# Rebalancing of a fused attention and MoE layer: warm-up matmuls on the tensor engine, later layer-norm statistics, prefix matmuls placed inside the pair loop, and the last expert's high-part split moved to the scalar engine

A Trainium2 kernel in raw Bass, reviewed for correctness before it was run.

## The reference

~~~python
import numpy as np
import jax
import jax.numpy as jnp
def _softmax(x, axis=-1):
    return jax.nn.softmax(x, axis=axis)
def _gelu(x):
    return jax.nn.gelu(x, approximate=True)
def _silu(x):
    return jax.nn.silu(x)
def _sigmoid(x):
    return jax.nn.sigmoid(x)
def _layernorm(x, axis=-1, eps=1e-05):
    m = jnp.mean(x, axis=axis, keepdims=True)
    v = jnp.var(x, axis=axis, keepdims=True)
    return (x - m) / jnp.sqrt(v + eps)
def _scatter_add(tgt, idx, src, axis=0):
    return tgt.at[idx].add(src)
def _segment_sum(src, seg, n):
    return jax.ops.segment_sum(src, seg, n)
kernel_name = 'mk_prb_d1_jaxref_r8_fafdae'
def setup_inputs(seed: int=0):
    np.random.seed(seed)
    _w = jnp.asarray
    def _L0_attn_setup():
        import jax, jax.numpy as jnp
        import numpy as np
        import math
        FEATURE_DIM = 16
        NUM_HEADS = 16
        HIDDEN = 128
        HEAD_DIM = HIDDEN // NUM_HEADS
        EPS = 1e-12
        IU, JU = np.triu_indices(FEATURE_DIM, 1)
        RD = math.sqrt(FEATURE_DIM)
        RRD = math.sqrt(RD)
        R2 = math.sqrt(2.0)
        def taylor_feature_map(x):
            x2 = x[..., :, None] * x[..., None, :]
            off = x2[..., IU, JU]
            diag = jnp.square(x)
            ones = jnp.ones_like(x[..., :1])
            return jnp.concatenate([ones, x / RRD, diag / (RD * R2), off / RD], axis=-1)
        key = jax.random.key(seed)
        k0, k1, k2, k3, k4 = jax.random.split(key, 5)
        b, t = (2, 64)
        s = 1.0 / math.sqrt(HIDDEN)
        return {'hidden_states': jax.random.normal(k0, (b, t, HIDDEN), jnp.float32), 'Wq': jax.random.normal(k1, (NUM_HEADS * FEATURE_DIM, HIDDEN), jnp.float32) * s, 'Wk': jax.random.normal(k2, (NUM_HEADS * FEATURE_DIM, HIDDEN), jnp.float32) * s, 'Wv': jax.random.normal(k3, (HIDDEN, HIDDEN), jnp.float32) * s, 'Wo': jax.random.normal(k4, (HIDDEN, HIDDEN), jnp.float32) * s}
    _L0_attn_in = _L0_attn_setup()
    def _L0_ffn_setup():
        import jax, jax.numpy as jnp
        import numpy as np
        B, F, D, H, E, K = (4, 256, 128, 256, 8, 2)
        key = jax.random.key(seed)
        ks = jax.random.split(key, 9)
        sc = lambda k, shape, fan_in: jax.random.normal(k, shape, jnp.float32) * fan_in ** (-0.5)
        return {'x': jax.random.normal(ks[0], (B, F, D), jnp.float32), 'rw1': sc(ks[1], (D, D), D), 'rb1': jnp.zeros((D,), jnp.float32), 'rw2': sc(ks[2], (D, E), D), 'rb2': jnp.zeros((E,), jnp.float32), 'ew1': sc(ks[3], (E, D, H), D), 'eb1': jnp.zeros((E, H), jnp.float32), 'ew2': sc(ks[4], (E, H, D), H), 'eb2': jnp.zeros((E, D), jnp.float32)}
    _L0_ffn_in = _L0_ffn_setup()
    _d = {'L0_attn_hidden_states': _L0_attn_in['hidden_states'], 'L0_attn_Wq': _L0_attn_in['Wq'], 'L0_attn_Wk': _L0_attn_in['Wk'], 'L0_attn_Wv': _L0_attn_in['Wv'], 'L0_attn_Wo': _L0_attn_in['Wo'], 'L0_ffn_rw1': _L0_ffn_in['rw1'], 'L0_ffn_rb1': _L0_ffn_in['rb1'], 'L0_ffn_rw2': _L0_ffn_in['rw2'], 'L0_ffn_rb2': _L0_ffn_in['rb2'], 'L0_ffn_ew1': _L0_ffn_in['ew1'], 'L0_ffn_eb1': _L0_ffn_in['eb1'], 'L0_ffn_ew2': _L0_ffn_in['ew2'], 'L0_ffn_eb2': _L0_ffn_in['eb2']}
    _x0 = _d['L0_attn_hidden_states']
    _d['L0_attn_hidden_states'] = jax.random.normal(jax.random.fold_in(jax.random.key(seed), 1), (8, 256, 128), dtype=_x0.dtype)
    del _x0
    return _d
def reference(L0_attn_hidden_states, L0_attn_Wq, L0_attn_Wk, L0_attn_Wv, L0_attn_Wo, L0_ffn_rw1, L0_ffn_rb1, L0_ffn_rw2, L0_ffn_rb2, L0_ffn_ew1, L0_ffn_eb1, L0_ffn_ew2, L0_ffn_eb2):
    def _L0_attn_ref(hidden_states, Wq, Wk, Wv, Wo):
        import jax, jax.numpy as jnp
        import numpy as np
        import math
        FEATURE_DIM = 16
        NUM_HEADS = 16
        HIDDEN = 128
        HEAD_DIM = HIDDEN // NUM_HEADS
        EPS = 1e-12
        IU, JU = np.triu_indices(FEATURE_DIM, 1)
        RD = math.sqrt(FEATURE_DIM)
        RRD = math.sqrt(RD)
        R2 = math.sqrt(2.0)
        def taylor_feature_map(x):
            x2 = x[..., :, None] * x[..., None, :]
            off = x2[..., IU, JU]
            diag = jnp.square(x)
            ones = jnp.ones_like(x[..., :1])
            return jnp.concatenate([ones, x / RRD, diag / (RD * R2), off / RD], axis=-1)
        b, t, _ = hidden_states.shape
        q = (hidden_states @ Wq.T).reshape(b, t, NUM_HEADS, FEATURE_DIM).transpose(0, 2, 1, 3)
        k = (hidden_states @ Wk.T).reshape(b, t, NUM_HEADS, FEATURE_DIM).transpose(0, 2, 1, 3)
        v = (hidden_states @ Wv.T).reshape(b, t, NUM_HEADS, HEAD_DIM).transpose(0, 2, 1, 3)
        q = taylor_feature_map(q)
        k = taylor_feature_map(k)
        kv = jnp.cumsum(k[..., None, :] * v[..., :, None], axis=2)
        y = jnp.einsum('bhtD,bhtdD->bhtd', q, kv)
        z = jnp.cumsum(k, axis=2)
        denom = jnp.sum(q * z, axis=-1, keepdims=True) + EPS
        y = y / denom
        y = y.transpose(0, 2, 1, 3).reshape(b, t, NUM_HEADS * HEAD_DIM)
        return y @ Wo.T
    def _L0_ffn_ref(x, rw1, rb1, rw2, rb2, ew1, eb1, ew2, eb2):
        import jax, jax.numpy as jnp
        import numpy as np
        B, F, D, H, E, K = (4, 256, 128, 256, 8, 2)
        b, f, d = x.shape
        t = x.reshape(b * f, d)
        logits = jax.nn.silu(t @ rw1 + rb1) @ rw2 + rb2
        vals, idx = jax.lax.top_k(logits, K)
        rows = jnp.arange(t.shape[0])[:, None]
        masked = jnp.full_like(logits, -jnp.inf).at[rows, idx].set(vals)
        w = jax.nn.softmax(masked, axis=1)
        eh = jax.nn.silu(jnp.einsum('td,edh->teh', t, ew1) + eb1[None])
        eo = jnp.einsum('teh,ehd->ted', eh, ew2) + eb2[None]
        y = t + jnp.einsum('te,ted->td', w, eo)
        return y.reshape(b, f, d)
    x = L0_attn_hidden_states
    xn = _layernorm(x, axis=-1)
    x = x + _L0_attn_ref(xn, L0_attn_Wq, L0_attn_Wk, L0_attn_Wv, L0_attn_Wo) + _L0_ffn_ref(xn, L0_ffn_rw1, L0_ffn_rb1, L0_ffn_rw2, L0_ffn_rb2, L0_ffn_ew1, L0_ffn_eb1, L0_ffn_ew2, L0_ffn_eb2)
    return x
_drawn_inputs = setup_inputs
def setup_inputs(seed=0):
    import zlib
    import numpy as np
    out = dict(_drawn_inputs(seed))
    spreads = {'L0_ffn_rb1': (0.0, 0.1),
     'L0_ffn_rb2': (0.0, 0.1),
     'L0_ffn_eb1': (0.0, 0.377),
     'L0_ffn_eb2': (0.0, 0.1)}
    factors = {}
    for name, (base, spread) in spreads.items():
        noise = np.random.default_rng([zlib.crc32(name.encode()), seed]).standard_normal(out[name].shape)
        drawn = base * np.exp(spread * noise) if base else spread * noise
        out[name] = jnp.asarray(drawn.astype(out[name].dtype))
    for name, factor in factors.items():
        out[name] = (out[name] * factor).astype(out[name].dtype)
    return out
~~~

## The kernel before

This version passed the check below.

Parts that the change does not touch are left out, as marked.

~~~python
import itertools
from contextlib import ExitStack
import concourse.bass as bass
from concourse import mybir
F32 = mybir.dt.float32
F32R = mybir.dt.float32r
BF16 = mybir.dt.bfloat16
I32 = mybir.dt.int32
U32 = mybir.dt.uint32
ALU = mybir.AluOpType
ACT = mybir.ActivationFunctionType
P = 128
RD = 4.0
EPS_LN = 1e-5
EPS_DEN = 1e-12
def fused_layer(nc, x, wqT, wkT, wvT, woT, rw1, rb1, rw2, rb2, ew1, eb1, ew2, eb2, out):
    B, TB, D = x.shape
    NT = TB // P
    TILES = B * NT
    FD = 16
    H = wqT.shape[1] // FD
    HD = D // H
    HD1 = HD + 1
    E, _, HID = ew1.shape
    NC = HID // P
    PAIRS = H // 2
    NG = H * FD // P
    Q_RUNS = ((0, 1, 2), (0, 1), (0,))
    K_RUNS = ((0,), (0,), (0, 1), (1, 2))
    KS = FD * 6
    STACK_DMAS = len(Q_RUNS) + len(K_RUNS)
    SW = TB + P
    VG = 32
    VROWS = NT * 4
    assert D == P and NT == 2 and PAIRS == E and NC == 2 and NG == 2
    x_v = x.rearrange("b (t p) d -> p (b t) d", p=P)
    out_v = out.rearrange("b (t p) d -> p (b t) d", p=P)
    parts_d = nc.dram_tensor("parts_scratch", (2, NG, 2, 3, P, TB), BF16, kind="Internal").ap()
    gate_d = nc.dram_tensor("gate_scratch", (2, E, TB), F32, kind="Internal").ap()
    with ExitStack() as ctx:
        def sb(name, shape, dt=F32):
            return ctx.enter_context(nc.sbuf_tensor(name, shape, dt))
        def bank(name, shape):
            return ctx.enter_context(nc.psum_tensor(name, shape, F32))
        def sem(name):
            return ctx.enter_context(nc.semaphore(name))
        ident = sb("ident", [P, P])
        silu_out = sb("silu_out", [P, 1])
        before = sb("before", [P, TB])
# ... lines 50 to 72 left out
        ew2_lo = sb("ew2_lo", [P, E * NC, D], F32R)
        x_all = sb("x_all", [P, TILES, D])
        stats = sb("stats", [P, TILES, 6])
        mv = sb("mv", [P, TILES, 2])
        var_eps = sb("var_eps", [P, TILES])
        rstd0 = sb("rstd0", [P, TILES])
        minus_half = sb("minus_half", [P, TILES])
        newton = sb("newton", [P, TILES])
        rstd = sb("rstd", [P, TILES])
        xn = sb("xn", [P, 2, NT, D])
        xT_hi = sb("xT_hi", [P, 2, TB], F32R)
# ... lines 84 to 98 left out
        yT = sb("yT", [P, TB])
        h_f = sb("h_f", [P, 2, NC, TB])
        weighed = sb("weighed", [P, 2, TB])
        h_hi = sb("h_hi", [P, 2, NC, TB], F32R)
        h_lo = sb("h_lo", [P, 2, NC, TB], F32R)
        lg = sb("lg", [P, NT, E])
# ... lines 105 to 113 left out
        rden = sb("rden", [P, VROWS * 2, 2])
        ps_s = bank("ps_s", [P, 2, 512])
        ps_h = bank("ps_h", [P, 2, 512])
        ps_o = bank("ps_o", [P, 512])
# ... lines 118 to 153 left out
        v_psum = sem("v_psum")
        v_ready = sem("v_ready")
        q_psum = sem("q_psum")
        part_h_done = sem("part_h_done")
        rest_done = sem("rest_done")
        part_m_done = sem("part_m_done")
        parts_ready = sem("parts_ready")
        parts_stored = [sem(f"parts_stored{g}") for g in range(NG)]
        stack_in = [sem(f"stack_in{g}") for g in range(NG)]
        s_psum = sem("s_psum")
        square_done = sem("square_done")
        mask_done = sem("mask_done")
        pv_done = sem("pv_done")
        h_psum = sem("h_psum")
        silu_done = sem("silu_done")
        h_hi_done = sem("h_hi_done")
        h_lo_done = sem("h_lo_done")
        o_psum = sem("o_psum")
        o_weighed = sem("o_weighed")
        o_added = sem("o_added")
        yn_ready = sem("yn_ready")
        num_psum = sem("num_psum")
        den_step = sem("den_step")
        y_ready = sem("y_ready")
        out_psum = sem("out_psum")
        sum_added = sem("sum_added")
        yT_psum = sem("yT_psum")
        yT_ready = sem("yT_ready")
        out_stored = sem("out_stored")
        ROUTE_STEPS = 9
        HALF = PAIRS // 2
        STATS_LATER = 3 * TILES // 4
        SMALL_DMAS = 3
        proj = [(wqk_hi[:, 0, :], wqk_lo[:, 0, :], wq_f[:, :]), (wqk_hi[:, 1, :], wqk_lo[:, 1, :], wk_f[:, :]),
                (rw1_hi[:, :], rw1_lo[:, :], rw1_f[:, :])]
        wv_pairs = wv_f[:, :].rearrange("p (g i d) -> p g i d", i=2, d=HD)
        proj += [(wv_hi[:, :, i * HD1:i * HD1 + HD], wv_lo[:, :, i * HD1:i * HD1 + HD], wv_pairs[:, :, i, :])
                 for i in range(2)]
        def for_batches(eng, batch):
            batch(0, 0, False, True)
            with eng.Fori(0, B // 2 - 1) as i:
                batch(i * 2 + 1, 1, True, True)
                batch(i * 2 + 2, 0, True, True)
            batch(B - 1, 1, True, False)
        def wait_used(eng, what, n):
            if not isinstance(n, int) or n > 0:
                eng.wait_ge(what, n)
        def qk_psum(b, g):
            return ps_y[:, :, :] if isinstance(b, int) and b == 0 and g == 1 else ps_q[:, :, :]
        block = ctx.enter_context(nc.Block())
        @block.sync
        def _(sp):
            sp.dma_start(x_all[:, 0:NT, :], x_v[:, 0:NT, :]).then_inc(first_x_in, 16)
            for n, (dst, src) in enumerate(((wq_f, wqT), (wk_f, wkT), (rw1_f, rw1), (wv_f, wvT))):
                sp.dma_start(dst[:, :], src).then_inc(proj_in[n], 16)
            for dst, src in ((rb1_c, rb1), (rw2_f, rw2), (rb2_b, rb2.to_broadcast([P, E]))):
                sp.dma_start(dst[:, :], src).then_inc(small_in, 16)
            sp.dma_start(x_all[:, NT:TILES, :], x_v[:, NT:TILES, :]).then_inc(other_x_in, 16)
            sp.dma_start(ew1_f[:, :, :], ew1.rearrange("e d h -> d e h")).then_inc(ew1_in, 16)
            for dst, src in ((eb1_c, eb1), (eb2_c, eb2), (wo_f, woT)):
                sp.dma_start(dst[:, :], src).then_inc(late_in, 16)
            def load_ew2(half):
                experts = slice(half * E // 2, (half + 1) * E // 2)
                sp.dma_start(ew2_f[:, NC * experts.start:NC * experts.stop, :],
                             ew2[experts, :, :].rearrange("e (c p) d -> p (e c) d", p=P)).then_inc(ew2_in[half], 16)
            def store_parts(b, r):
                for g in range(NG):
                    wait_used(sp, stack_in[g], b * (16 * STACK_DMAS))
                    sp.nop(nofuse=True)
                    sp.wait_ge(parts_ready, b * NG + (g + 1))
                    sp.nop(nofuse=True)
                    sp.dma_start(parts_d[r, g, :, :, :, :].rearrange("m s p t -> p (m s) t"),
                                 parts[:, g, :, :, :].rearrange("p m s t -> p (m s) t")).then_inc(parts_stored[g], 16)
            def load_stacks(b, r, used):
                for g in range(NG):
                    sp.wait_ge(parts_stored[g], (b + 1) * 16)
                    sp.nop(nofuse=True)
                    if g == 0:
                        wait_used(sp, s_psum, used)
                        sp.nop(nofuse=True)
                    for stack, m, runs in ((q_stack, 0, Q_RUNS), (k_stack, 1, K_RUNS)):
                        row = 0
# ... lines 236 to 241 left out
            def spread_gate(b, r, used):
                sp.wait_ge(gateT_ready, b + 1)
                sp.nop(nofuse=True)
                wait_used(sp, gate_in, b * 16)
                sp.nop(nofuse=True)
                sp.dma_start(gate_d[r, :, :], gateT[:, :]).then_inc(gate_stored, 16)
                sp.wait_ge(gate_stored, (b + 1) * 16)
                sp.nop(nofuse=True)
                wait_used(sp, o_weighed, used)
                sp.nop(nofuse=True)
                sp.dma_start(gate_b[:, r, :, :].rearrange("p e t -> p (e t)"),
                             gate_d[r:r + 1, :, :].rearrange("o e t -> o (e t)").to_broadcast([P, E * TB])
                             ).then_inc(gate_in, 16)
            def store(b):
                sp.wait_ge(sum_added, b + 2)
                sp.nop(nofuse=True)
                sp.dma_start(out_v[:, bass.ds(b * NT, NT), :], x_all[:, bass.ds(b * NT, NT), :]).then_inc(out_stored, 16)
            store_parts(0, 0)
# ... lines 260 to 262 left out
            spread_gate(0, 0, 0)
            def batch(b, r, has_last, has_next):
                if has_next:
                    store_parts(b + 1, 1 - r)
                    load_stacks(b + 1, 1 - r, b * PAIRS)
                    spread_gate(b + 1, 1 - r, b * E)
                if has_last:
                    store(b - 1)
            for_batches(sp, batch)
# ... lines 272 to 274 left out
        def _(pool):
            pool.memset(minus_half[:, :], -0.5).then_inc(const_step, 1)
            pool.memset(ident[:, :], 0.0).then_inc(const_step, 1)
            pool.memset(before[:, :], 1.0).then_inc(const_step, 1)
            pool.memset(den_row[:, :, :], 0.0).then_inc(const_step, 1)
            pool.wait_ge(const_step, 4)
            pool.affine_select(out=ident[:, :], in_=ident[:, :], compare_op=ALU.not_equal, fill=1.0,
                               base=0, pattern=[[-1, P]], channel_multiplier=1).then_inc(const_step, 1)
            pool.affine_select(out=before[:, 0:P], in_=before[:, 0:P], compare_op=ALU.is_ge, fill=0.0,
# ... lines 284 to 288 left out
            pool.iota(iota8[:, :], pattern=[[1, E]], base=0, channel_multiplier=0,
                      allow_small_or_imprecise_dtypes=True).then_inc(const_step, 1)
            def residual(b, r):
                pool.wait_ge(xn_ready, NT * (b + 1))
                pool.nop(nofuse=True)
                pool.tensor_tensor(x_all[:, bass.ds(b * NT, NT), :], x_all[:, bass.ds(b * NT, NT), :],
                                   xn[:, r, :, :], ALU.add).then_inc(residual_ready, 1)
            def part_l(b, g):
                pool.wait_ge(part_m_done, b * NG + (g + 1))
                pool.tensor_tensor(parts[:, g, :, 2, :], rest[:, g, :, :], parts[:, g, :, 1, :],
                                   ALU.subtract).then_inc(parts_ready, 1)
            def power(t0, t1, n):
                pool.wait_ge(var_done, n)
                pool.tensor_tensor(rstd0[:, t0:t1], var_eps[:, t0:t1], minus_half[:, t0:t1],
                                   ALU.pow).then_inc(pow_done, 1)
            def low_weights(e):
                pool.wait_ge(ew2_hi_done, e + 1)
                pool.tensor_tensor(ew2_lo[:, NC * e:NC * (e + 1), :], ew2_f[:, NC * e:NC * (e + 1), :],
                                   ew2_hi[:, NC * e:NC * (e + 1), :].bitcast(F32),
                                   ALU.subtract).then_inc(ew2_lo_done, 1)
            def mask(b, k):
                pool.wait_ge(square_done, b * PAIRS + (k + 1))
                pool.nop(nofuse=True)
                for j in range(2):
                    diag = w_att[:, k, j, :].rearrange("p (n q) -> p n q", q=P)[:, 0:3:2, :]
                    last = pool.affine_select(out=diag, in_=diag, compare_op=ALU.is_ge, fill=0.0, base=0,
                                              pattern=[[0, 2], [1, P]], channel_multiplier=-1)
                last.then_inc(mask_done, 1)
            def add_expert(b, r, e):
                pool.wait_ge(o_weighed, b * E + (e + 1))
                if e > 1:
                    pool.wait_ge(o_added, b * (E - 1) + (e - 1))
                pool.tensor_tensor(oT[:, r, :], oT[:, r, :], weighed[:, e % 2, :], ALU.add).then_inc(o_added, 1)
            power(0, NT, 1)
            for n, (hi, lo, w) in enumerate(proj):
                pool.wait_ge(w_hi_done, n + 1)
                pool.tensor_tensor(lo, w, hi.bitcast(F32), ALU.subtract).then_inc(w_lo_done, 1)
            power(NT, 2 * NT, 2)
            for e in range(E // 2):
                low_weights(e)
            power(2 * NT, STATS_LATER, 3)
            def batch(b, r, has_last, has_next):
                for k in range(PAIRS):
                    if has_next and k == 3:
                        part_l(b + 1, 1)
                    if not has_last and k == 6:
                        power(STATS_LATER, TILES, 3 + 2)
                    if not has_last and k < E // 2:
                        low_weights(E // 2 + k)
                    mask(b, k)
                    if k >= 3:
                        add_expert(b, r, k - 2)
                    elif has_last and k < 2:
                        add_expert(b - 1, 1 - r, E - 2 + k)
                    if has_next and k == 2:
                        part_l(b + 1, 0)
                    if k == 5:
                        residual(b, r)
            for_batches(pool, batch)
            add_expert(B - 1, 1, E - 2)
            add_expert(B - 1, 1, E - 1)
        @block.scalar
        def _(act):
            def split_proj(n):
                if n < len(proj_in):
                    act.wait_ge(proj_in[n], 16)
                if n == 3:
                    act.wait_ge(const_step, 9)
                act.activation(proj[n][0], proj[n][2], ACT.Copy).then_inc(w_hi_done, 1)
            def split_ew1(e):
                act.activation(ew1_hi[:, e, :], ew1_f[:, e, :], ACT.Copy).then_inc(ew1_hi_done, 1)
            def split_ew2(e):
                act.activation(ew2_hi[:, NC * e:NC * (e + 1), :], ew2_f[:, NC * e:NC * (e + 1), :],
                               ACT.Copy).then_inc(ew2_hi_done, 1)
            def xT(b, r):
                act.wait_ge(xT_psum, b + 1)
                act.activation(xT_hi[:, r, :], ps_t[:, 0:TB], ACT.Copy).then_inc(xT_hi_done, 1)
            def part_h(b, g):
                act.wait_ge(q_psum, b * NG + (g + 1))
                wait_used(act, parts_stored[g], b * 16)
                act.activation(parts[:, g, :, 0, :], qk_psum(b, g), ACT.Copy).then_inc(part_h_done, 1)
            def part_m(b, g):
                act.wait_ge(rest_done, b * NG + (g + 1))
                act.activation(parts[:, g, :, 1, :], rest[:, g, :, :], ACT.Copy).then_inc(part_m_done, 1)
            def r1(b, r):
                act.wait_ge(r1_psum, b + 1)
# ... lines 375 to 378 left out
            def gate_T(b):
                act.wait_ge(gateT_psum, b + 1)
                wait_used(act, gate_stored, b * 16)
                act.activation(gateT[:, :], ps_t[0:E, 0:TB], ACT.Copy).then_inc(gateT_ready, 1)
            act.wait_ge(const_step, 1)
            act.activation(silu_out[:, :], minus_half[:, 0:1], ACT.Silu)
# ... lines 385 to 389 left out
            split_proj(4)
            part_h(0, 0)
            part_m(0, 0)
            part_h(0, 1)
            part_m(0, 1)
            act.wait_ge(small_in, 16 * SMALL_DMAS)
            r1(0, 0)
            act.wait_ge(ew1_in, 16)
            split_ew1(0)
            split_ew1(1)
            tanh(0)
            for e in range(2, E):
                split_ew1(e)
            act.wait_ge(ew2_in[0], 16)
            for e in range(E // 2):
                split_ew2(e)
            gate_T(0)
            act.wait_ge(late_in, 16 * 3)
            def square(b, k):
                act.wait_ge(s_psum, b * PAIRS + (k + 1))
                if k % HALF == 0:
                    wait_used(act, pv_done, b * 2 - 1 + k // HALF)
                act.activation(w_att[:, k, :, :], ps_s[:, :, 0:SW], ACT.Square, bias=1.0,
                               scale=1.0 / RD).then_inc(square_done, 1)
            def silu(b, e):
                act.wait_ge(h_psum, b * E + (e + 1))
                wait_used(act, h_lo_done, b * E + max(e - 1, 0))
                for c in range(NC):
                    last = act.activation(h_f[:, e % 2, c, :], ps_h[:, e % 2, c * TB:(c + 1) * TB], ACT.Silu,
                                          bias=eb1_c[:, e * NC + c:e * NC + c + 1])
                last.then_inc(silu_done, 1)
            def leave(b):
                act.wait_ge(pv_done, b * 2 + 2)
                wait_used(act, num_psum, b)
                act.activation(yn[:, :, :], ps_y[:, :, :], ACT.Copy).then_inc(yn_ready, 1)
            def y_T(b):
                act.wait_ge(yT_psum, b + 1)
                wait_used(act, out_psum, b)
                act.activation(yT[:, :], ps_q[:, 0, :], ACT.Copy).then_inc(yT_ready, 1)
            def batch(b, r, has_last, has_next):
                for k in range(PAIRS):
                    if has_next and k in (2, 3):
                        part_m(b + 1, k - 2)
                    square(b, k)
                    silu(b, k)
                    if not has_last and k < E // 2:
                        if k == 0:
                            act.wait_ge(ew2_in[1], 16)
                        split_ew2(E // 2 + k)
                    if has_next:
                        if k == 0:
                            xT(b + 1, 1 - r)
                        if k in (1, 2):
                            part_h(b + 1, k - 1)
                        if k == 1:
                            r1(b + 1, 1 - r)
                        if k == 3:
                            tanh(b + 1)
                        if k == 5:
                            gate_T(b + 1)
                    if has_last:
                        if k == 1:
                            leave(b - 1)
# ... lines 453 to 458 left out
        def _(dve):
            ln_steps = itertools.count(1)
            def ordered(instruction):
                instruction.then_inc(ln_step, 1)
                dve.wait_ge(ln_step, next(ln_steps))
            def variance(t0, t1):
                for t in range(t0, t1):
                    last = dve.bn_stats(stats[:, t, :], x_all[:, t, :])
# ... lines 467 to 484 left out
            dve.wait_ge(first_x_in, 16)
            variance(0, NT)
            deviation(0, NT, 1)
            normalise(0, 0)
# ... lines 489 to 501 left out
            def route_choose(b):
# ... lines 503 to 507 left out
                dve.wait_ge(lg_read, b + 1)
                dve.nop(nofuse=True)
                for t in range(NT):
                    dve.max(top[:, t, :], lg[:, t, :]).then_inc(route_step, 1)
# ... lines 512 to 536 left out
                dve.tensor_tensor(v_b[:, r, :, :, HD1:2 * HD1].rearrange("p t g d -> p (t g) d"),
                                  ps_t[:, :].rearrange("p (n c) -> p n c", c=VG)[:, :, HD1:2 * HD1],
                                  den_row[:, 0:1, HD1:2 * HD1].to_broadcast([P, NT * 8, HD1]), ALU.add)
                dve.tensor_tensor(v_pad[:, r, :, :, :].rearrange("p t g c -> p t (g c)"),
                                  ps_t[:, :].rearrange("p (t c) -> p t c", t=NT),
                                  den_row[:, :, :].rearrange("p g c -> p (g c)").unsqueeze(1).to_broadcast([P, NT, 8 * VG]),
                                  ALU.add).then_inc(v_ready, 1)
            xT(0, 0)
            dve.wait_ge(const_step, 11)
            for g in range(NG):
                qk_rest(0, g)
                dve.wait_ge(part_m_done, g + 1)
                dve.tensor_tensor(parts[:, g, :, 2, :], rest[:, g, :, :], parts[:, g, :, 1, :],
                                  ALU.subtract).then_inc(parts_ready, 1)
            dve.wait_ge(small_in, 16 * SMALL_DMAS)
            dve.wait_ge(other_x_in, 16)
            route_choose(0)
            split_ew1(0)
            variance(NT, 2 * NT)
            route_weigh(0, 0)
            v(0, 0)
            split_ew1(1)
            deviation(NT, 2 * NT, 2)
            for e in range(2, E):
                split_ew1(e)
            variance(2 * NT, STATS_LATER)
            dve.wait_ge(late_in, 16 * 3)
            dve.nop(nofuse=True).then_inc(sum_added, 1)
            def split_h(b, e):
                dve.wait_ge(silu_done, b * E + (e + 1))
                wait_used(dve, o_psum, b * E + max(e - 1, 0))
                dve.tensor_copy(h_hi[:, e % 2, :, :], h_f[:, e % 2, :, :]).then_inc(h_hi_done, 1)
                dve.wait_ge(h_hi_done, b * E + (e + 1))
                dve.tensor_tensor(h_lo[:, e % 2, :, :], h_f[:, e % 2, :, :], h_hi[:, e % 2, :, :].bitcast(F32),
                                  ALU.subtract).then_inc(h_lo_done, 1)
            def weigh(b, r, e):
                if e == 0:
                    dve.wait_ge(gate_in, (b + 1) * 16)
                    dst = oT[:, r, :]
                else:
                    dst = weighed[:, e % 2, :]
                    if e > 2:
                        dve.wait_ge(o_added, b * (E - 1) + (e - 2))
                    else:
                        wait_used(dve, o_added, b * (E - 1))
                dve.wait_ge(o_psum, b * E + (e + 1))
                dve.scalar_tensor_tensor(out=dst, in0=ps_o[:, 0:TB], scalar=eb2_c[:, e:e + 1],
                                         in1=gate_b[:, r, e, :], op0=ALU.add, op1=ALU.mult).then_inc(o_weighed, 1)
            def divide(b):
                dve.wait_ge(num_psum, b + 1)
                num = ps_q[:, :, :].rearrange("p t (g c) -> p (t g) c", c=VG)[:, :, 0:2 * HD1].rearrange(
                    "p g (i d) -> p g i d", d=HD1)
                dve.tensor_scalar(den[:, :, :], num[:, :, :, HD], 2 * EPS_DEN, None, ALU.add).then_inc(den_step, 1)
                dve.wait_ge(den_step, b * 2 + 1)
                dve.reciprocal(rden[:, :, :], den[:, :, :]).then_inc(den_step, 1)
                dve.wait_ge(den_step, b * 2 + 2)
                dve.tensor_tensor(y[:, :, :].rearrange("p t (g i d) -> p (t g) i d", i=2, d=HD), num[:, :, :, 0:HD],
                                  rden[:, :, :].unsqueeze(3).to_broadcast([P, VROWS * 2, 2, HD]),
                                  ALU.mult).then_inc(y_ready, 1)
            def add_out(b):
                dve.wait_ge(out_psum, b + 1)
                dve.wait_ge(residual_ready, b + 1)
                dve.nop(nofuse=True)
                res = x_all[:, bass.ds(b * NT, NT), :]
                dve.tensor_tensor(res, ps_t[:, 0:TB].rearrange("p (t d) -> p t d", d=D), res,
                                  ALU.add).then_inc(sum_added, 1)
            def batch(b, r, has_last, has_next):
                for k in range(PAIRS):
                    if has_next and k == 0:
                        wait_used(dve, residual_ready, b)
                        wait_used(dve, xT_psum, b)
                        normalise(b + 1, 1 - r)
                    if k > 0:
                        split_h(b, k - 1)
                    elif has_last:
                        split_h(b - 1, E - 1)
                    if k > 1:
                        weigh(b, r, k - 2)
                    elif has_last:
                        weigh(b - 1, 1 - r, E - 2 + k)
                    if not has_last:
                        if k in (4, 5):
                            n = (TILES - STATS_LATER) // 2
                            variance(STATS_LATER + (k - 4) * n, STATS_LATER + (k - 3) * n)
                        if k == 7:
                            deviation(2 * NT, TILES, 4)
                    if has_next:
                        if k == 0:
                            xT(b + 1, 1 - r)
                        if k in (1, 2):
                            qk_rest(b + 1, k - 1)
                        if k == 3:
                            route_choose(b + 1)
                        if k == 4:
                            route_weigh(b + 1, 1 - r)
                            v(b + 1, 1 - r)
                    if has_last:
                        if k == 4:
                            divide(b - 1)
                        if k == 7:
                            add_out(b - 1)
            for_batches(dve, batch)
            split_h(B - 1, E - 1)
            weigh(B - 1, 1, E - 2)
            divide(B - 1)
            weigh(B - 1, 1, E - 1)
            add_out(B - 1)
        @block.tensor
        def _(pe):
            def mm3(dst, lhs, rhs, start=True, stop=True, **kw):
                pe.matmul(dst, lhs[0], rhs[0], start=start, stop=False, **kw)
                pe.matmul(dst, lhs[0], rhs[1], start=False, stop=False, **kw)
                return pe.matmul(dst, lhs[1], rhs[0], start=False, stop=stop, **kw)
            def xT_of(r, cols=slice(0, TB)):
                return xT_hi[:, r, cols], xT_lo[:, r, cols]
            def xT(b, r):
                pe.wait_ge(xn_ready, NT * (b + 1))
                wait_used(pe, sum_added, b - 1)
                wait_used(pe, gateT_ready, b)
                for t in range(NT):
                    last = pe.transpose(ps_t[:, t * P:(t + 1) * P], xn[:, r, t, :], ident[:, :])
                last.then_inc(xT_psum, 1)
            def r1(b, r):
                mm3(ps_t[:, 0:TB], (rw1_hi[:, :], rw1_lo[:, :]), xT_of(r)).then_inc(r1_psum, 1)
            def logits(b, r):
                pe.wait_ge(r1_ready, b + 1)
                for t in range(NT):
                    last = pe.matmul(ps_t[:, t * E:(t + 1) * E], r1T[:, r, t * P:(t + 1) * P], rw2_f[:, :],
                                     start=True, stop=True)
                last.then_inc(lg_psum, 1)
            def v(b, r):
                pe.wait_ge(lg_read, b + 1)
                w = [s[:, :, :].rearrange("p g c -> p (g c)") for s in (wv_hi, wv_lo)]
                for t in range(NT):
                    last = mm3(ps_t[:, t * TB:(t + 1) * TB], xT_of(r, slice(t * P, (t + 1) * P)), w)
                last.then_inc(v_psum, 1)
            def gate_T(b, r):
                pe.wait_ge(v_ready, b + 1)
                pe.wait_ge(gate_ready, b + 1)
                for t in range(NT):
                    last = pe.transpose(ps_t[0:E, t * P:(t + 1) * P], gate[:, r, t, :], ident[:, :])
                last.then_inc(gateT_psum, 1)
            def qk(b, r, g):
                if g == 0:
                    pe.wait_ge(xT_lo_done, b + 1)
# ... lines 682 to 687 left out
            def scores(b, r, k):
                wait_used(pe, square_done, b * PAIRS + k)
                for j in range(2):
                    h = 2 * k + j
                    pe.matmul(ps_s[:, j, 0:TB], k_stack[:, r, h, 0:P], q_stack[:, r, h, :], start=True, stop=True)
                    last = pe.matmul(ps_s[:, j, TB:SW], k_stack[:, r, h, P:TB], q_stack[:, r, h, P:TB],
                                     start=True, stop=True)
                last.then_inc(s_psum, 1)
            def prefix_v(b, r):
                wait_used(pe, yn_ready, b)
                for a in range(2):
                    va = [v_pad[:, r, t, 4 * a:4 * (a + 1), :].rearrange("p g c -> p (g c)") for t in range(NT)]
                    pe.matmul(ps_y[:, a, :], va[0], before[:, :], start=(a == 0), stop=False, skip_group_check=True)
                    pe.matmul(ps_y[:, a, P:TB], va[1], before[:, 0:P], start=False, stop=False, skip_group_check=True)
            def weigh_v(b, r, half):
                pe.wait_ge(mask_done, b * PAIRS + HALF * (half + 1))
                for j in range(2):
                    for t, cols in ((0, slice(0, TB)), (1, slice(TB, SW))):
                        for g in range(HALF):
# ... lines 707 to 712 left out
                            last = pe.matmul(dst, w, w_att[:, k, j, cols], start=False,
                                             stop=(half == 1 and j == 1 and t == 1), skip_group_check=True)
                last.then_inc(pv_done, 1)
            def hidden(b, r, e):
                wait_used(pe, silu_done, b * E + max(e - 1, 0))
                for c in range(NC):
                    w = [s[:, e, c * P:(c + 1) * P] for s in (ew1_hi, ew1_lo)]
                    last = mm3(ps_h[:, e % 2, c * TB:(c + 1) * TB], w, xT_of(r))
                last.then_inc(h_psum, 1)
            def expert_out(b, e):
                pe.wait_ge(h_lo_done, b * E + (e + 1))
                wait_used(pe, o_weighed, b * E + e)
                for c in range(NC):
                    w = [s[:, e * NC + c, :] for s in (ew2_hi, ew2_lo)]
                    last = mm3(ps_o[:, 0:TB], w, (h_hi[:, e % 2, c, :], h_lo[:, e % 2, c, :]),
                               start=(c == 0), stop=(c == NC - 1))
                last.then_inc(o_psum, 1)
            def num_T(b):
                pe.wait_ge(yn_ready, b + 1)
                pe.wait_ge(rest_done, b_groups(b))
                for t in range(NT):
                    for a in range(2):
                        last = pe.transpose(ps_q[:, t, a * P:(a + 1) * P], yn[:, a, t * P:(t + 1) * P], ident[:, :])
                last.then_inc(num_psum, 1)
            def b_groups(b):
                return min(NG * (b + 3), NG * B) if isinstance(b, int) else NG * (b + 3)
            def sum_out(b, r, last_batch):
                pe.wait_ge(o_added, (b + 1) * (E - 1))
                pe.wait_ge(yT_ready, b + 1)
                if not last_batch:
                    pe.wait_ge(gateT_ready, b + 3)
                for t in range(NT):
                    pe.matmul(ps_t[:, t * D:(t + 1) * D], oT[:, r, t * P:(t + 1) * P], ident[:, :],
                              start=True, stop=False)
                    last = pe.matmul(ps_t[:, t * D:(t + 1) * D], yT[:, t * P:(t + 1) * P], wo_f[:, :],
                                     start=False, stop=True)
                last.then_inc(out_psum, 1)
            def y_T(b):
                pe.wait_ge(y_ready, b + 1)
                for t in range(NT):
                    last = pe.transpose(ps_q[:, 0, t * P:(t + 1) * P], y[:, t, :], ident[:, :])
                last.then_inc(yT_psum, 1)
            pe.wait_ge(const_step, 6)
            xT(0, 0)
            pe.wait_ge(w_lo_done, 2)
            for g in range(NG):
                qk(0, 0, g)
            pe.wait_ge(w_lo_done, 3)
            r1(0, 0)
            pe.wait_ge(small_in, 16 * SMALL_DMAS)
            logits(0, 0)
            pe.wait_ge(w_lo_done, 5)
            v(0, 0)
            gate_T(0, 0)
            def batch(b, r, has_last, has_next):
                if not has_last:
                    prefix_v(b, r)
                    pe.wait_ge(ew1_lo_done, 1)
                    hidden(b, r, 0)
                for k in range(PAIRS):
                    if k % HALF == 0:
                        pe.wait_ge(stack_in[k // HALF], (b + 1) * (16 * STACK_DMAS))
                    scores(b, r, k)
                    if k > 1:
                        if not has_last:
                            pe.wait_ge(ew2_lo_done, k - 1)
                        expert_out(b, k - 2)
                    elif has_last:
                        expert_out(b - 1, E - 2 + k)
                    if has_last or k > 0:
                        if not has_last:
                            pe.wait_ge(ew1_lo_done, k + 1)
                        hidden(b, r, k)
                    if has_last:
                        if k == 3:
                            num_T(b - 1)
                        if k == 5:
                            y_T(b - 1)
                    if has_last and k == 3:
                        prefix_v(b, r)
                    if k == 4:
                        weigh_v(b, r, 0)
                    if has_next:
                        if k == 0:
                            xT(b + 1, 1 - r)
                        if k in (1, 2):
                            qk(b + 1, 1 - r, k - 1)
                    if has_last and k == 1:
                        weigh_v(b - 1, 1 - r, 1)
                    if has_next:
                        if k == 1:
                            r1(b + 1, 1 - r)
                        if k == 2:
                            logits(b + 1, 1 - r)
                        if k == 3:
                            v(b + 1, 1 - r)
                        if k == 5:
                            gate_T(b + 1, 1 - r)
                    if has_last and k == 6:
                        sum_out(b - 1, 1 - r, not has_next)
            for_batches(pe, batch)
            expert_out(B - 1, E - 2)
            weigh_v(B - 1, 1, 1)
            expert_out(B - 1, E - 1)
            num_T(B - 1)
            y_T(B - 1)
            sum_out(B - 1, 1, True)
def kernel(**inputs):
    import numpy as np
    import concourse.bacc as bacc
    from concourse.bass_utils import run_bass_kernel_spmd
    g = {k: np.asarray(v) for k, v in inputs.items()}
    A, M = "L0_attn_", "L0_ffn_"
    E, _, HID = g[M + "ew1"].shape
# ... lines 827 to 839 left out
    for name, a in laid.items():
        arrays[name] = np.ascontiguousarray(a)
        args.append(nc.dram_tensor(name, a.shape, mybir.dt.from_np(a.dtype), kind="ExternalInput").ap())
    args.append(nc.dram_tensor("out", laid["x"].shape, F32, kind="ExternalOutput").ap())
# ... lines 844 to 847 left out
~~~

## The change

The change shortens the prologue and takes work off the vector engine. Half of the layer-norm statistics are deferred into the first batch, in four slices at k = 2 to 5. Dummy identity matmuls keep the tensor engine's clock up while it waits in the prologue, and every batch now issues its prefix matmuls at k = 3. The scalar engine, which has just produced the last expert's SiLU, also writes that expert's float32r high part, so the vector engine only has to subtract.

~~~diff
--- before.py
+++ after.py
@@ -181,9 +181,9 @@
         yT_ready = sem("yT_ready")
         out_stored = sem("out_stored")
         ROUTE_STEPS = 9
         HALF = PAIRS // 2
-        STATS_LATER = 3 * TILES // 4
+        STATS_LATER = TILES // 2
         SMALL_DMAS = 3
         proj = [(wqk_hi[:, 0, :], wqk_lo[:, 0, :], wq_f[:, :]), (wqk_hi[:, 1, :], wqk_lo[:, 1, :], wk_f[:, :]),
                 (rw1_hi[:, :], rw1_lo[:, :], rw1_f[:, :])]
         wv_pairs = wv_f[:, :].rearrange("p (g i d) -> p g i d", i=2, d=HD)
@@ -331,9 +331,9 @@
                 for k in range(PAIRS):
                     if has_next and k == 3:
                         part_l(b + 1, 1)
                     if not has_last and k == 6:
-                        power(STATS_LATER, TILES, 3 + 2)
+                        power(STATS_LATER, TILES, 3 + 4)
                     if not has_last and k < E // 2:
                         low_weights(E // 2 + k)
                     mask(b, k)
                     if k >= 3:
@@ -417,8 +417,12 @@
                 for c in range(NC):
                     last = act.activation(h_f[:, e % 2, c, :], ps_h[:, e % 2, c * TB:(c + 1) * TB], ACT.Silu,
                                           bias=eb1_c[:, e * NC + c:e * NC + c + 1])
                 last.then_inc(silu_done, 1)
+                if e == E - 1:
+                    act.wait_ge(silu_done, b * E + (e + 1))
+                    act.wait_ge(o_psum, b * E + (e - 1))
+                    act.activation(h_hi[:, e % 2, :, :], h_f[:, e % 2, :, :], ACT.Copy).then_inc(h_hi_done, 1)
             def leave(b):
                 act.wait_ge(pv_done, b * 2 + 2)
                 wait_used(act, num_psum, b)
                 act.activation(yn[:, :, :], ps_y[:, :, :], ACT.Copy).then_inc(yn_ready, 1)
@@ -564,9 +568,10 @@
             dve.nop(nofuse=True).then_inc(sum_added, 1)
             def split_h(b, e):
                 dve.wait_ge(silu_done, b * E + (e + 1))
                 wait_used(dve, o_psum, b * E + max(e - 1, 0))
-                dve.tensor_copy(h_hi[:, e % 2, :, :], h_f[:, e % 2, :, :]).then_inc(h_hi_done, 1)
+                if e < E - 1:
+                    dve.tensor_copy(h_hi[:, e % 2, :, :], h_f[:, e % 2, :, :]).then_inc(h_hi_done, 1)
                 dve.wait_ge(h_hi_done, b * E + (e + 1))
                 dve.tensor_tensor(h_lo[:, e % 2, :, :], h_f[:, e % 2, :, :], h_hi[:, e % 2, :, :].bitcast(F32),
                                   ALU.subtract).then_inc(h_lo_done, 1)
             def weigh(b, r, e):
@@ -614,11 +619,11 @@
                         weigh(b, r, k - 2)
                     elif has_last:
                         weigh(b - 1, 1 - r, E - 2 + k)
                     if not has_last:
-                        if k in (4, 5):
-                            n = (TILES - STATS_LATER) // 2
-                            variance(STATS_LATER + (k - 4) * n, STATS_LATER + (k - 3) * n)
+                        if k in (2, 3, 4, 5):
+                            n = (TILES - STATS_LATER) // 4
+                            variance(STATS_LATER + (k - 2) * n, STATS_LATER + (k - 1) * n)
                         if k == 7:
                             deviation(2 * NT, TILES, 4)
                     if has_next:
                         if k == 0:
@@ -646,8 +651,11 @@
             def mm3(dst, lhs, rhs, start=True, stop=True, **kw):
                 pe.matmul(dst, lhs[0], rhs[0], start=start, stop=False, **kw)
                 pe.matmul(dst, lhs[0], rhs[1], start=False, stop=False, **kw)
                 return pe.matmul(dst, lhs[1], rhs[0], start=False, stop=stop, **kw)
+            def warm_up(n):
+                for _ in range(n):
+                    pe.matmul(ps_s[:, 0, 0:P], ident[:, :], ident[:, :], start=True, stop=True)
             def xT_of(r, cols=slice(0, TB)):
                 return xT_hi[:, r, cols], xT_lo[:, r, cols]
             def xT(b, r):
                 pe.wait_ge(xn_ready, NT * (b + 1))
@@ -752,22 +760,24 @@
                 for t in range(NT):
                     last = pe.transpose(ps_q[:, 0, t * P:(t + 1) * P], y[:, t, :], ident[:, :])
                 last.then_inc(yT_psum, 1)
             pe.wait_ge(const_step, 6)
+            warm_up(18)
             xT(0, 0)
             pe.wait_ge(w_lo_done, 2)
             for g in range(NG):
                 qk(0, 0, g)
             pe.wait_ge(w_lo_done, 3)
             r1(0, 0)
+            warm_up(24)
             pe.wait_ge(small_in, 16 * SMALL_DMAS)
             logits(0, 0)
             pe.wait_ge(w_lo_done, 5)
             v(0, 0)
+            warm_up(16)
             gate_T(0, 0)
             def batch(b, r, has_last, has_next):
                 if not has_last:
-                    prefix_v(b, r)
                     pe.wait_ge(ew1_lo_done, 1)
                     hidden(b, r, 0)
                 for k in range(PAIRS):
                     if k % HALF == 0:
@@ -787,9 +797,9 @@
                         if k == 3:
                             num_T(b - 1)
                         if k == 5:
                             y_T(b - 1)
-                    if has_last and k == 3:
+                    if k == 3:
                         prefix_v(b, r)
                     if k == 4:
                         weigh_v(b, r, 0)
                     if has_next:
~~~

## The check

The check is the build for the chip, then a run in the instruction-level simulator with its race detector on. The run must end, and the outputs must be finite and agree with the reference within bounds. The ways it can end:

A. it passes
B. a data race: two accesses to the same memory (SBUF, PSUM or DRAM) that nothing orders, a PSUM bank conflict among them
C. a semaphore race: a wait that different increments can meet, or an increment or clear that is not ordered with a wait and can change what the wait sees
D. deadlock or hang: instructions wait on each other for ever, whether the build finds the cycle, the simulator stops, or the run times out
E. NaN or inf turns up in an output or on the way
F. wrong values: finite, but they differ from the reference by more than the check allows
G. a read of memory that was never written or still holds another tile's data, or an access out of bounds
H. the build refuses the kernel: no space, an operand or instruction that the hardware rules do not allow, or a check of the builder such as low-precision accumulation
I. the chip stops the program with an error

## The review, before the run

Sizes: B = 8, TILES = 16, E = PAIRS = 8, HALF = 4.

**Statistics: safe.** `variance` raises `var_done` for tiles 0-2, 2-4 and 4-8 (count 3). The four slices 8-10, 10-12, 12-14 and 14-16 bring it to 7. `power(STATS_LATER, TILES, 3 + 4)` waits for 7, and it is still the fourth `pow_done`, as `deviation(2 * NT, TILES, 4)` needs. Pool waits at k = 6 and the vector engine finishes at k = 5, as before. Pool's `residual(0)` touches only tiles 0 and 1.

**Warm-up: safe.** `ident` is covered by `pe.wait_ge(const_step, 6)`, the same wait `xT` relies on. The output `ps_s[:, 0, 0:P]` stays inside one bank. Nobody reads it before `scores(0, 0)` overwrites it with `start=True` from the same in-order engine. The fp32 identity matmul already appears in `sum_out`.

**`prefix_v` at k = 3: safe.** It still precedes `weigh_v(b, r, 0)` at k = 4. In batch 0 it is later on the tensor engine than before, so the earlier readers of `ps_y` and the `v_ready` wait in `gate_T(0, 0)` still come first. Later batches already ran it there.

**Last expert's data: safe.** The scalar engine writes `h_hi[:, 1]` after `o_psum >= 8b+6`, so expert 5 has finished reading that slot. `h_lo_done >= 8b+6` shows that the vector engine's subtract for expert 5 is done too. `silu_done >= 8b+8` covers its own `h_f`. `h_f[:, 1]` is rewritten only after batch b's `h_lo_done` reaches 8b+8.

**No deadlock there.** `expert_out(b, 5)` precedes `hidden(b, r, 7)` on the tensor engine, so the `h_psum` wait already implies the `o_psum` wait. ACT.Copy into float32r is already used for the weights.

**`h_hi_done`: least trusted.** It used to have one incrementer. Now the vector engine raises it for experts 0 to 6 and the scalar engine for expert 7. The vector engine's wait counts on a fixed order: `dve.wait_ge(h_hi_done, b * E + (e + 1))`.

Take e = 6, with the semaphore at 8b+6 after expert 5. The vector engine issues `tensor_copy` for expert 6 and waits for 8b+7 before the subtract reads `h_hi[:, 0]`. If the scalar engine's expert-7 copy increments first, that wait is met while expert 6's copy may still be in flight.

What could order expert 7's copy after expert 6's copy:
- `silu(b, 7)` waits `h_lo_done >= 8b + max(e-1, 0)` = 8b+6. That covers expert 5 only.
- `h_psum >= 8b+8` comes from `hidden(b, r, 7)`, which waits `silu_done >= 8b+6`.
- `o_psum >= 8b+6` comes from `expert_out(b, 5)`. It needs `h_lo_done >= 8b+6` and `o_weighed >= 8b+5`, that is `weigh(b, r, 4)`. The vector engine runs that at k = 6, before `split_h(b, 6)` at k = 7.
- `s_psum >= 8b+8` needs only `square_done`.
- `sum_out(b-1)` at k = 6 and `gate_T(b+1)` at k = 5 reach back to vector work at k = 4 or earlier.

None of these passes through `split_h(b, 6)`. Two unordered increments can meet the wait for 8b+7, and the scalar increment is unordered with that wait. This already holds in batch 0. The Trainium skill's VectorE page says a same-engine read after write needs a semaphore, so the wait matters.

In normal timing the vector copy wins: expert 7 still needs a square, two SiLU passes and its copy. Values would then be right, but a detector that works on ordering should object. `parts_ready` also has two incrementers, but there `rest_done` and `part_m_done` chain the vector engine's increments ahead of Pool's. No such chain exists here. A separate semaphore for the scalar engine's copy, or a scalar wait on `h_lo_done >= 8b+7`, would close it.

Chances: A 11%, B 8%, C 75%, D 2%, E 0.5%, F 1.5%, G 0.5%, H 1%, I 0.5%.

Forecast: C

## The result

The version failed with a semaphore race.

~~~text
SemaphoreRace: Activation (I-813) increments semaphore 154:h_hi_done from 7 to 8 and is not ordered after DVE (I-1334)'s wait for it >= 7, which can be met by DVE (I-1332) (incremented it to 7) and also by this update: on hardware the wait may pass after either.
~~~

## The repair

A later version passed the same check. Against the failing version:

~~~diff
--- before.py
+++ after.py
@@ -161,18 +161,19 @@
         parts_stored = [sem(f"parts_stored{g}") for g in range(NG)]
         stack_in = [sem(f"stack_in{g}") for g in range(NG)]
         s_psum = sem("s_psum")
         square_done = sem("square_done")
         mask_done = sem("mask_done")
         pv_done = sem("pv_done")
         h_psum = sem("h_psum")
         silu_done = sem("silu_done")
         h_hi_done = sem("h_hi_done")
+        last_h_hi_done = sem("last_h_hi_done")
         h_lo_done = sem("h_lo_done")
         o_psum = sem("o_psum")
         o_weighed = sem("o_weighed")
         o_added = sem("o_added")
         yn_ready = sem("yn_ready")
         num_psum = sem("num_psum")
         den_step = sem("den_step")
         y_ready = sem("y_ready")
         out_psum = sem("out_psum")
@@ -415,19 +416,19 @@
                 act.wait_ge(h_psum, b * E + (e + 1))
                 wait_used(act, h_lo_done, b * E + max(e - 1, 0))
                 for c in range(NC):
                     last = act.activation(h_f[:, e % 2, c, :], ps_h[:, e % 2, c * TB:(c + 1) * TB], ACT.Silu,
                                           bias=eb1_c[:, e * NC + c:e * NC + c + 1])
                 last.then_inc(silu_done, 1)
                 if e == E - 1:
                     act.wait_ge(silu_done, b * E + (e + 1))
                     act.wait_ge(o_psum, b * E + (e - 1))
-                    act.activation(h_hi[:, e % 2, :, :], h_f[:, e % 2, :, :], ACT.Copy).then_inc(h_hi_done, 1)
+                    act.activation(h_hi[:, e % 2, :, :], h_f[:, e % 2, :, :], ACT.Copy).then_inc(last_h_hi_done, 1)
             def leave(b):
                 act.wait_ge(pv_done, b * 2 + 2)
                 wait_used(act, num_psum, b)
                 act.activation(yn[:, :, :], ps_y[:, :, :], ACT.Copy).then_inc(yn_ready, 1)
             def y_T(b):
                 act.wait_ge(yT_psum, b + 1)
                 wait_used(act, out_psum, b)
                 act.activation(yT[:, :], ps_q[:, 0, :], ACT.Copy).then_inc(yT_ready, 1)
             def batch(b, r, has_last, has_next):
@@ -565,19 +566,21 @@
                 split_ew1(e)
             variance(2 * NT, STATS_LATER)
             dve.wait_ge(late_in, 16 * 3)
             dve.nop(nofuse=True).then_inc(sum_added, 1)
             def split_h(b, e):
                 dve.wait_ge(silu_done, b * E + (e + 1))
                 wait_used(dve, o_psum, b * E + max(e - 1, 0))
                 if e < E - 1:
                     dve.tensor_copy(h_hi[:, e % 2, :, :], h_f[:, e % 2, :, :]).then_inc(h_hi_done, 1)
-                dve.wait_ge(h_hi_done, b * E + (e + 1))
+                    dve.wait_ge(h_hi_done, b * (E - 1) + (e + 1))
+                else:
+                    dve.wait_ge(last_h_hi_done, b + 1)
                 dve.tensor_tensor(h_lo[:, e % 2, :, :], h_f[:, e % 2, :, :], h_hi[:, e % 2, :, :].bitcast(F32),
                                   ALU.subtract).then_inc(h_lo_done, 1)
             def weigh(b, r, e):
                 if e == 0:
                     dve.wait_ge(gate_in, (b + 1) * 16)
                     dst = oT[:, r, :]
                 else:
                     dst = weighed[:, e % 2, :]
                     if e > 2:
~~~

## Which parts matter

Each of these was run through the same check:

- only the part of the repair at lines 170 to 170 (from `h_lo_done = sem("h_lo_done")`) of the failing version: failed with a semaphore race, as before
- the repair without its part at lines 424 to 424 (from `act.activation(h_hi[:, e % 2, :, :], h_f[:, e % 2, :, :], ACT.Copy).th`) of the failing version: failed with a semaphore race, as before
- the repair without its part at lines 574 to 574 (from `dve.wait_ge(h_hi_done, b * E + (e + 1))`) of the failing version: deadlocked ("DeadlockException: Deadlock detected! / simulate(): machine quiescent with 8 timeline(s) still parked — deadlock: /   core 0 I-1407: parked on SemWait { wait: SyncWait { sync_type: semaphore, id: 154, ant_name: Some("h_hi_done"), wait_mode: sem_ge_reg, wait_value: None, wait_reg: Some("DVE_tmp_1400") }, receive_overhead_ns: 7 }")

## Why

**The fault.** After the change `h_hi_done` has two incrementers. The vector engine raises it for experts 0 to 6 under `if e < E - 1:`. The scalar engine raises it for expert 7 with `act.activation(h_hi[:, e % 2, :, :], h_f[:, e % 2, :, :], ACT.Copy).then_inc(h_hi_done, 1)`. The vector wait still reads the semaphore as one ordered count: `dve.wait_ge(h_hi_done, b * E + (e + 1))`.

**The arithmetic.** The count is never cleared in the printed code, so 7 to 8 happens once, in batch 0. The wait for 7 is then `split_h(0, 6)`, 0 * 8 + 7. I-1332 is expert 6's `tensor_copy`, I-1334 the wait behind it, and I-813 the scalar copy for expert 7.

Suppose the vector copy for expert 6 is slow. The count stands at 6, and the scalar increment could take it to 7. The wait passes, and the subtract reads `h_hi[:, 0]` while expert 6's copy may be in flight.

Nothing in the printed lines forbids this. The scalar engine's `h_lo_done` wait in `silu(0, 7)` is for 6, which covers expert 5. Its `o_psum` wait is for 6, met by `expert_out(0, 5)`, which also looks back only to expert 5. In the simulated run the vector increment came first; the tool objects that no dependency makes it come first.

**The repair.** It has three parts:
- It declares `last_h_hi_done`.
- It moves the scalar increment to it.
- It splits the vector wait: `b * (E - 1) + (e + 1)` on `h_hi_done` for seven increments a batch, and `b + 1` on `last_h_hi_done` for expert 7.

Each of these two semaphores now has one incrementing engine, so a count names one event again. The scalar's next increment of `last_h_hi_done`, in batch b+1, follows a wait for `h_lo_done` at 8(b+1)+6. That count is reached only after the vector engine has passed the wait for b + 1. This cures the ordering rather than hiding the report.

**What the part runs show.**
- The declaration alone leaves the same race.
- Without the scalar part, the scalar engine still raises `h_hi_done`, and the race remains.
- Without the wait part the kernel deadlocks. On the vector queue `split_h(b - 1, E - 1)` runs at k = 0 of the first loop trip and wants 8, but `h_hi_done` gets only 7 in batch 0. The next line that raises it is `split_h(b, 0)`'s copy at k = 1, later on the same queue, behind the parked wait. The register wait `sem_ge_reg` fits a wait inside the loop.

So the moved increment and the changed waits must go together.

**Not involved.** The `STATS_LATER` lines, the four `variance` slices, the `power` count, `warm_up` and the moved `prefix_v` are untouched by the repair, which passes. Neither of the two new `act.wait_ge` lines needed to change.

**Not settled.** A scalar wait on `h_lo_done` at `b * E + (e)` before the copy would also order it after expert 6's wait; not run. No run shows whether the failing version's outputs were right.

## On a chip

It could do harm: if the scalar copy for expert 7 finished before the vector copy for expert 6, the subtract could read stale `h_hi[:, 0]`, since the Trainium skill's VectorE page says a same-engine read after write needs a semaphore. By the code the scalar copy comes after another expert's matmuls and two SiLU passes, so the vector copy would usually win; nothing shown was run on a chip.

## The review in hindsight

The forecast was right, and the deciding step was to ask what orders the new incrementer after the old one's wait: "It used to have one incrementer. Now the vector engine raises it for experts 0 to 6 and the scalar engine for expert 7." The review then took e = 6, worked out 8b+7, and traced the scalar engine's nearest waits back to find that none of those passes through `split_h(b, 6)`. The tool's "from 7 to 8" and wait for >= 7 are that case in batch 0, which the review also named.

It kept two questions apart: the data of `h_hi[:, 1]` was ordered, yet the semaphore was not. It also checked `parts_ready`, another semaphore with two incrementers, and let it stand; the repaired version passes with it unchanged.

Of its two proposed cures, the separate semaphore matches the repair that passed. The scalar wait on `h_lo_done >= 8b+7` is not run, so "would close it" is confirmed only for the first. No real flaw shows in the reasoning about `h_hi_done`.

## What to carry to other kernels

When work moves from one engine to another and keeps its old semaphore, list every incrementer of that semaphore and check, for each wait, that the later increments are ordered after it or after the increments it counts. Ordering the moved write's own data is not enough: here slot `h_hi[:, 1]` was ordered, but the count was not, and the count guards the read of `h_hi[:, 0]`. A separate semaphore for the second engine cured it here, but every wait's arithmetic must be recounted and each new semaphore's next increment checked against its wait; moving the increment without the wait deadlocked.
